# A change to a kernel

A Trainium2 kernel in raw Bass. Each change is traced through the code before it is run; then its result is given, and at the end why.

## The inputs

From the reference program:

~~~python
kernel_name = 'mk_xattn_ffn_d4_seqx_r8_5ffce7'
~~~

The reference program's inputs, by name, type and shape:

~~~text
x: float32 [8, 256, 128]
ctx_1024: float32 [8, 256, 128]
mask_Bx1xSxS2_ik1: int32 [8, 1, 256, 256]
mask_Bx1x1xS2_if1: int32 [8, 1, 1, 256]
mask_1x1xSxS2_fk1: float32 [1, 1, 256, 256]
L0_xattn_igate_kernel: float32 [384, 4]
L0_xattn_igate_bias: float32 [4]
L0_xattn_fgate_kernel: float32 [384, 4]
L0_xattn_fgate_bias: float32 [4]
L0_xattn_rms_scale: float32 [32]
L0_ffn_clip_x: float32 [1]
L0_ffn_clip_down: float32 [1]
L0_ffn_w_gate: float32 [352, 128]
L0_ffn_w_up: float32 [352, 128]
L0_ffn_w_down: float32 [128, 352]
L1_xattn_W_out: float32 [128, 128]
L1_xattn_b_out: float32 [128]
L1_ffn_w_gate: float32 [384, 128]
L1_ffn_w_up: float32 [384, 128]
L1_ffn_w_down: float32 [128, 384]
L2_xattn_Wv: float32 [8, 8]
L2_xattn_Wk: float32 [8, 8]
L2_xattn_Wq: float32 [8, 8]
L2_xattn_Wo: float32 [128, 128]
L2_xattn_bo: float32 [128]
L2_ffn_Wqkv: float32 [6, 128, 3072]
L2_ffn_q_scale: float32 [6, 64]
L2_ffn_k_scale: float32 [6, 64]
L2_ffn_Wo: float32 [6, 1024, 128]
L2_ffn_ln_g: float32 [6, 128]
L2_ffn_ln_b: float32 [6, 128]
L2_ffn_W1: float32 [6, 128, 682]
L2_ffn_b1: float32 [6, 682]
L2_ffn_W2: float32 [6, 341, 128]
L2_ffn_b2: float32 [6, 128]
L3_xattn_wq: float32 [128, 128]
L3_xattn_bq: float32 [128]
L3_xattn_wk: float32 [128, 128]
L3_xattn_bk: float32 [128]
L3_xattn_wv: float32 [128, 128]
L3_xattn_bv: float32 [128]
L3_xattn_wo: float32 [128, 128]
L3_xattn_bo: float32 [128]
L3_ffn_ln1_w: float32 [128]
L3_ffn_ln1_b: float32 [128]
L3_ffn_ln2_w: float32 [128]
L3_ffn_ln2_b: float32 [128]
L3_ffn_conv_w: float32 [128, 1, 3]
L3_ffn_attn_w: float32 [128, 384]
L3_ffn_proj_w: float32 [128, 128]
L3_ffn_router_w: float32 [128, 4]
L3_ffn_expert_wv: float32 [4, 128, 1024]
L3_ffn_expert_proj: float32 [4, 512, 128]
~~~

## The kernel

This version passes the check below. Parts that the changes do not touch are left out, as marked.

~~~python
from contextlib import ExitStack
import numpy as np
import concourse.bass as bass
from concourse import mybir
ALU = mybir.AluOpType
ACT = mybir.ActivationFunctionType
F32 = mybir.dt.float32
BF16 = mybir.dt.bfloat16
I32 = mybir.dt.int32
AX = mybir.AxisListType
P = 128
B, S, E = 8, 256, 128
# ... lines 13 to 17 left out
class Steps:
    def __init__(self, eng, sem, base=0):
        self.eng, self.sem, self.base, self.n = eng, sem, base, 0
    def then(self, ins):
        self.n += 1
        ins.then_inc(self.sem, 1)
        self.eng.wait_ge(self.sem, self.base + self.n)
# ... lines 25 to 28 left out
def run_stage(nc, names, body):
    with ExitStack() as ctx:
        handles = [ctx.enter_context(nc.semaphore(f"{n}_{nc.next_id()}")) for n in names]
        body(*handles)
        nums = sorted(h.num for h in handles)
        first = nums[0]
        for n, after in zip(nums, nums[1:] + [None]):
            if after != n + 1:
                nc.gpsimd.sem_clear(range(first, n + 1))
                first = after
        nc.all_engine_barrier()
# ... lines 40 to 66 left out
def layer_norm(nc, C, HT, gain=None, shift=None, src=None):
    src = C.XT if src is None else src
# ... lines 69 to 160 left out
def mlstm_gates(nc, C, G):
    def body(loaded, projected, u_split, exp_ready, own, w_ready, softplus_ready, lf_ready, lf_turned, cs_ready, cs_turned, M_ready, M_turned, m_ready, floor_ready):
        with ExitStack() as s:
# ... lines 164 to 179 left out
            GV = bankG[:, 0:NT * 2 * L0_NH].rearrange("p (t g) -> p t g", t=NT)
# ... lines 181 to 274 left out
def mlstm_heads(nc, C, G):
    NH, HD = L0_NH, L0_HD
# ... lines 277 to 281 left out
            sel = sb("sel", [NH, NH, P])
# ... lines 283 to 286 left out
            VA = sb("VA", [P, 2, NH, HD + 1])
# ... lines 288 to 303 left out
                    def values(h):
                        pe.wait_ge(c_ready, b * NH + (h + 1))
                        nc.tensor.matmul(bankO[:, h * 33:(h + 1) * 33], cT[:, h, 0:P], VA[:, 0, h, :], start=True, stop=True, skip_group_check=True)
                        nc.tensor.matmul(bankO[:, (4 + h) * 33:(5 + h) * 33], cT[:, h, P:2 * P], VA[:, 0, h, :], start=True, stop=False, skip_group_check=True)
                        return nc.tensor.matmul(bankO[:, (4 + h) * 33:(5 + h) * 33], cT[:, h, 2 * P:3 * P], VA[:, 1, h, :], start=False, stop=True, skip_group_check=True)
# ... lines 309 to 386 left out
    G = Core()
    with ExitStack() as s:
        sb = sbuf(nc, s)
        G.query_exponent = sb("query_exponent", [L0_NH, TOK])
        G.em_col, G.key_factor, G.query_factor, G.key_exponent = (sb(n, [P, NT * L0_NH]) for n in ("em_col", "key_factor", "query_factor", "key_exponent"))
# ... lines 392 to 529 left out
            mx, am, mt, rem = sb("mx", [P, 1]), sb("am", [P, 1]), sb("mt", [P, 3]), sb("rem", [P, 1])
# ... lines 531 to 570 left out
        sb = sbuf(nc, s)
# ... lines 572 to 578 left out
NH, HD = 16, 8
NG = NH // 2
STACK = [(0, 3, 0, 0), (3, 2, 1, 0), (5, 1, 2, 0)]
ROWS = 6 * HD
def split_parts(nc, C, A, QT, KT):
    def body(hi, rest1, mid, rest2, lo, stored):
        with ExitStack() as s:
            sb = sbuf(nc, s)
            parts = sb("parts", [P, 2, 3, TOK], BF16)
# ... lines 588 to 590 left out
            def _(act):
                for n, src in enumerate((QT, KT)):
                    nc.scalar.activation(parts[:, n, 0, :], src[:, :], ACT.Copy).then_inc(hi, 1)
                for n in range(2):
                    act.wait_ge(rest1, n + 1)
                    nc.scalar.activation(parts[:, n, 1, :], rest[:, n, :], ACT.Copy).then_inc(mid, 1)
                for n in range(2):
                    act.wait_ge(rest2, n + 1)
                    nc.scalar.activation(parts[:, n, 2, :], rest[:, n, :], ACT.Copy).then_inc(lo, 1)
            @block.vector
            def _(dve):
                for n, src in enumerate((QT, KT)):
                    dve.wait_ge(hi, n + 1)
                    nc.vector.tensor_tensor(rest[:, n, :], src[:, :], parts[:, n, 0, :], ALU.subtract).then_inc(rest1, 1)
                for n in range(2):
                    dve.wait_ge(mid, n + 1)
                    nc.vector.tensor_tensor(rest[:, n, :], rest[:, n, :], parts[:, n, 1, :], ALU.subtract).then_inc(rest2, 1)
            @block.sync
            def _(sp):
                for k, done in enumerate((hi, mid, lo)):
                    for n in range(2):
                        sp.wait_ge(done, n + 1)
                        sp.dma_start(C.qk_parts[n, k, :, :], parts[:, n, k, :]).then_inc(stored, 16)
                sp.wait_ge(stored, 96)
# ... lines 615 to 814 stand in the diff
            sb = sbuf(nc, s)
            mi = sb("mi", [P, B, 2, S], I32)
            wo_rows = sb("wo_rows", [P, E])
            block = s.enter_context(nc.Block())
            @block.sync
            def _(sp):
                sp.dma_start(mi[:, :, :, :], C.i["mask_Bx1xSxS2_ik1"].rearrange("b o (t p) k -> p (b o) t k", p=P)).then_inc(loaded, 16)
                sp.dma_start(wo_rows[:, :], C.i["L1_xattn_W_out"]).then_inc(loaded, 16)
                sp.dma_start(A.bo_t[:, :], C.i["L1_xattn_b_out"].unsqueeze(1)).then_inc(loaded, 16)
# ... lines 824 to 847 left out
def l1_xattn(nc, C):
    layer_norm(nc, C, C.HT)
    split_parts(nc, C, None, C.HT, C.CT)
    A = Core()
    with ExitStack() as s:
        sb = sbuf(nc, s)
        A.MQ, A.MK = sb("MQ", [P, B, 2, S], BF16), sb("MK", [P, B, 2, S], BF16)
        A.wo_t, A.bo_t = sb("wo_t", [P, E]), sb("bo_t", [P, 1])
        VA = sb("VA", [P, NT, NH * (HD + 1)])
        A.VA, A.VA4 = VA, VA[:, :, :].rearrange("p n (h e) -> p n h e", h=NH)
        l1_prepare(nc, C, A)
        A.wo, A.bo = A.wo_t[:, :], A.bo_t[:, :]
        A.scale = float(E) ** -0.5
        A.key_mask = None
        MQf, MKf = A.MQ[:, :, :, :].rearrange("p b t s -> p (b t s)"), A.MK[:, :, :, :].rearrange("p b t s -> p (b t s)")
        A.masks = [(lambda b: MQf[:, bass.ds(b * (2 * S), 2 * S)], lambda b: MKf[:, bass.ds(b * (2 * S), 2 * S)])]
# ... lines 864 to 896 left out
def l2_prepare(nc, C, A):
    def body(loaded, spread, rep_ready, rep_kept, mask_made, stored, own):
        with ExitStack() as s:
# ... lines 900 to 920 left out
            def _(dve):
                dve.wait_ge(loaded, 16 * 7)
                nc.vector.tensor_scalar(mb[:, :], mi[:, :], 0, -1e20, ALU.is_equal, ALU.mult).then_inc(mask_made, 1)
                for n in range(3):
                    last = nc.vector.tensor_copy(w8r[:, n, :, :], w8[:, n, :].unsqueeze(1).to_broadcast([HD, NH, HD]))
# ... lines 926 to 933 left out
            def _(pe):
# ... lines 935 to 937 left out
                nc.tensor.transpose(C.ps[0][:, P:2 * P], wo_rows[:, :], C.ident[:, :]).then_inc(rep_ready, 1)
    run_stage(nc, ["loaded", "spread", "rep_ready", "rep_kept", "mask_made", "stored", "own"], body)
def l2_xattn(nc, C):
    layer_norm(nc, C, C.HT)
    A = Core()
    with ExitStack() as s:
        sb = sbuf(nc, s)
        A.bd = sb("bd", [P, 3, P])
        A.wo_t, A.bo_t = sb("wo_t", [P, E]), sb("bo_t", [P, 1])
        VA = sb("VA", [P, NT, NH * (HD + 1)])
        A.VA, A.VA4 = VA, VA[:, :, :].rearrange("p n (h e) -> p n h e", h=NH)
        l2_prepare(nc, C, A)
        A.w = {"q": A.bd[:, 0, :], "k": A.bd[:, 1, :], "v": A.bd[:, 2, :]}
        A.qk_bias = {"q": (0.0, 1.0), "k": (0.0, 1.0)}
        A.v_bias = None
        with ExitStack() as s2:
            A.QT, A.KT = sbuf(nc, s2)("QT", [P, TOK]), sbuf(nc, s2)("KT", [P, TOK])
            project_qkv(nc, C, A, None)
# ... lines 956 to 962 stand in the diff
    def body(loaded, made, turned, own):
        with ExitStack() as s:
            sb = sbuf(nc, s)
            mf, r = sb("mf", [P, 2, S]), sb("mr", [P, 2, S])
            block = s.enter_context(nc.Block())
            @block.sync
            def _(sp):
# ... lines 970 to 972 left out
                for n, name in enumerate("qko"):
                    sp.dma_start(A.bt[:, n:n + 1], C.i[f"L3_xattn_b{name}"].unsqueeze(1)).then_inc(loaded, 16)
                sp.dma_start(A.v_bias[:, :], C.i["L3_xattn_bv"].unsqueeze(0).to_broadcast([P, E])).then_inc(loaded, 16)
# ... lines 976 to 997 left out
def l3_xattn(nc, C):
    layer_norm(nc, C, C.HT)
    A = Core()
    with ExitStack() as s:
        sb = sbuf(nc, s)
        A.wt, A.bt, A.v_bias = sb("w_qkvo", [P, 4, E]), sb("b_qko", [P, 3]), sb("v_bias", [P, E])
        A.MQ, A.MK = sb("MQ3", [P, 3, 2, S], BF16), sb("MK3", [P, 3, 2, S], BF16)
        VA = sb("VA", [P, NT, NH * (HD + 1)])
        A.VA, A.VA4 = VA, VA[:, :, :].rearrange("p n (h e) -> p n h e", h=NH)
        l3x_prepare(nc, C, A)
        A.w = {"q": A.wt[:, 0, :], "k": A.wt[:, 1, :], "v": A.wt[:, 2, :]}
        A.qk_bias = {"q": (A.bt[:, 0:1], float(HD) ** -0.5), "k": (A.bt[:, 1:2], 1.0)}
# ... lines 1010 to 1013 left out
        A.wo, A.bo = A.wt[:, 3, :], A.bt[:, 2:3]
        A.scale = 1.0
        A.key_mask = None
        A.masks = [(lambda b, k=k: A.MQ[:, k, :, :].rearrange("p t s -> p (t s)"), lambda b, k=k: A.MK[:, k, :, :].rearrange("p t s -> p (t s)")) for k in range(3)]
# ... lines 1018 to 1059 left out
def l1_ffn_body(nc, C, F):
    N3 = 3 * TOK
    def body(xmax, spread, x_ready, gu_ready, gu_kept, sig_in, sig_out, o_int, y_ready, added, own):
        with ExitStack() as s:
            sb = sbuf(nc, s)
            U, G, SG = sb("U", [P, 3, TOK]), sb("G", [P, 3, TOK]), sb("SG", [P, 3, TOK])
# ... lines 1066 to 1166 left out
KW = WIN + P
# ... lines 1168 to 1170 left out
def local_attention(nc, C, L, layer):
    def body(loaded, tables, xs_ready, f_full, f_free, t1_ready, swapped, t2_ready, n2_summed, n2_ready, root_ready, rot_ready, s_ready, e_ready, x_ready, t_ready, pt_kept, o_ready,
             o_kept, w_full, w_free, v_moved, own_b, own_f, own_a, own_t):
        with ExitStack() as s:
# ... lines 1175 to 1179 left out
            TB = sb("TB", [P, 2, 2, LD])
# ... lines 1181 to 1217 left out
            def _(pe):
# ... lines 1219 to 1265 left out
                def values(u, c, first):
                    J, p = u
                    pe.wait_ge(pt_kept, J * 4 + (c + 1))
                    if not (first and c == 0):
                        pe.wait_ge(o_kept, J * 4 + c)
                    for k in range(4):
                        h = 4 * c + k
                        out = bankO[:, k * (LD + 1):(k + 1) * (LD + 1)]
                        mm = nc.tensor.matmul(out, pO[:, c % 2, k, :], VV[:, p, h, :], start=True, stop=(p == 0), skip_group_check=True)
                        if p == 1:
                            mm = nc.tensor.matmul(out, pP[:, c % 2, k, :], VP[:, h, :], start=False, stop=True, skip_group_check=True)
                    mm.then_inc(o_ready, 1)
# ... lines 1278 to 1285 left out
                def project(J):
                    pe.wait_ge(w_free, J * 3 + 2)
                    for g in range(8):
                        mm = nc.tensor.matmul(bankW[:, 0:P], Wo[:, g, :], oT[:, g, :], start=(g == 0), stop=(g == 7))
                    mm.then_inc(w_full, 1)
                def steps(bk, fr, batches, moved, first=False, before=True):
# ... lines 1292 to 1310 left out
                    values(bk, 1, False)
                    scores(bk, 3, moved)
                    turn_p(bk, 2)
                    turn_o(bk, 0, not before)
# ... lines 1315 to 1325 stand in the diff
                with pe.Fori(1, B - 1) as b:
                    steps((b * 2, 0), (b * 2 + 1, 1), b + 1, None)
                    steps((b * 2 + 1, 1), (b * 2 + 2, 0), b + 2, b + 1)
                steps((2 * B - 2, 0), (2 * B - 1, 1), B, None)
                steps((2 * B - 1, 1), None, None, B)
                project(2 * B - 1)
            @block.vector
            def _(dve):
# ... lines 1334 to 1336 left out
                nc.vector.memset(lnb[:, :], 0.5 * SH * float(np.log(2.0))).then_inc(own_t, 1)
                dve.wait_ge(loaded, 16 * 12)
                for p in range(2):
                    nc.vector.tensor_tensor(TA[:, p, :, :], base[:, 0, p, :, :], scl[:, :, :], ALU.mult)
                    last = nc.vector.tensor_tensor(TB[:, p, :, :], base[:, 1, p, :, :], scw[:, :, :], ALU.mult)
                last.then_inc(tables, 1)
                def shift(b, first):
# ... lines 1344 to 1346 left out
                    nc.vector.tensor_copy(xs[64:P, 1:S], C.XT[64:P, bass.ds(b * S, S - 1)]).then_inc(xs_ready, 1)
                def front_a(u, half):
                    J, p = u
                    H = slice(HH * half, HH * half + HH)
                    dve.wait_ge(f_free, J * FRONT_ROUNDS + (2 * half + 2))
                    nc.vector.tensor_reduce(n2[:, half, :, :], sq[:, :, H, :], AX.X, ALU.add).then_inc(n2_summed, 1)
                    nc.vector.tensor_tensor(t1[:, :, H, :], qk[:, :, H, :], TA[:, p, :, :].unsqueeze(2).to_broadcast([P, 2, HH, LD]), ALU.mult).then_inc(t1_ready, 1)
                    dve.wait_ge(n2_summed, J * 2 + (half + 1))
                    nc.vector.tensor_scalar(n2[:, half, :, :], n2[:, half, :, :], 1e-24, None, ALU.max).then_inc(n2_ready, 1)
                def front_scale(u, half, st):
                    J, p = u
                    H = slice(HH * half, HH * half + HH)
                    x = rt[:, half, :, :]
                    dve.wait_ge(root_ready, J * 2 + (half + 1))
                    dve.wait_ge(n2_ready, J * 2 + (half + 1))
                    st.then(nc.vector.tensor_tensor(x, n2[:, half, :, :], ry2[:, half, :, :], ALU.mult))
                    st.then(nc.vector.tensor_scalar(x, x, -0.5, 1.5, ALU.mult, ALU.add))
                    st.then(nc.vector.tensor_tensor(x, x, ry[:, half, :, :], ALU.mult))
                    dve.wait_ge(t2_ready, J * 2 + (half + 1))
                    nc.vector.tensor_tensor(t1[:, :, H, :], t1[:, :, H, :], x.unsqueeze(3).to_broadcast([P, 2, HH, LD]), ALU.mult).then_inc(rot_ready, 1)
                def centre(u, c, st):
# ... lines 1368 to 1373 left out
                    for hh in range(2):
                        last = nc.vector.tensor_tensor(e[:, c % 2, hh, :, :], v[:, hh, :, :], mx[:, c % 2, hh, :].unsqueeze(2).to_broadcast([P, 2, KW]), ALU.subtract)
                    last.then_inc(e_ready, 1)
                def normalise(u, c, st):
                    J, p = u
                    dve.wait_ge(o_ready, J * 4 + (c + 1))
                    v = bankO[:, 0:4 * (LD + 1)].rearrange("p (k d) -> p k d", k=4)
                    st.then(nc.vector.reciprocal(rec[:, :], v[:, :, LD]))
                    nc.vector.tensor_tensor(ob[:, 4 * c:4 * c + 4, :], v[:, :, 0:LD], rec[:, :].unsqueeze(2).to_broadcast([P, 4, LD]), ALU.mult).then_inc(o_kept, 1)
                def residual(J):
                    dve.wait_ge(w_full, J * 3 + 3)
                    x = C.XT[:, bass.ds(J * P, P)] if not isinstance(J, int) else C.XT[:, J * P:(J + 1) * P]
                    nc.vector.tensor_tensor(x, x, bankW[:, 0:P], ALU.add).then_inc(w_free, 1)
                def steps(bk, fr, batch=None, first=False, prev=True):
# ... lines 1388 to 1400 left out
                    if fr is not None:
                        front_a(fr, 0)
                    if prev:
                        residual(bk[0] - 1)
                    normalise(bk, 0, sb_)
# ... lines 1406 to 1415 stand in the diff
                        front_scale(fr, 1, st)
                    assert sb_.n == 8
                dve.wait_ge(tables, 1)
                steps(None, (0, 0), 0, True)
# ... lines 1420 to 1446 left out
            def _(act):
                nc.scalar.preload_act_table_set(LN_EXP)
                act.wait_ge(own_t, 1)
                def keep_front(u, r, first):
# ... lines 1451 to 1468 left out
                    else:
                        kind, half = r % 2, (r - 6) // 2
                        G = slice(4 * half, 4 * half + 4)
# ... lines 1472 to 1480 left out
                def weights(u, c):
                    J, p = u
                    act.wait_ge(e_ready, J * 4 + (c + 1))
                    v = e[:, c % 2, :, :, :].rearrange("p a x k -> p (a x k)")
                    nc.scalar.activation(v, v, ACT.Exp, scale=8.0).then_inc(x_ready, 1)
# ... lines 1486 to 1497 left out
                def steps(bk, fr, first=False):
# ... lines 1499 to 1515 left out
                    if fr is not None:
                        root(fr, 0)
                    f(2)
                    weights(bk, 2)
                    f(3)
                    keep_p(bk, 2)
                    keep_o(bk, 0)
# ... lines 1523 to 1534 stand in the diff
                    steps((b * 2 + 1, 1), (b * 2 + 2, 0))
                steps((2 * B - 2, 0), (2 * B - 1, 1))
                steps((2 * B - 1, 1), None)
    run_stage(nc, ["loaded", "tables", "xs_ready", "f_full", "f_free", "t1_ready", "swapped", "t2_ready", "n2_summed", "n2_ready", "root_ready", "rot_ready", "s_ready", "e_ready", "x_ready", "t_ready",
                   "pt_kept", "o_ready", "o_kept", "w_full", "w_free", "v_moved", "own_b", "own_f", "own_a", "own_t"], body)
def geglu_prepare(nc, C, L, layer):
    def body(loaded):
        with nc.Block() as block:
            @block.sync
            def _(sp):
                one = lambda name: C.i[f"L2_ffn_{name}"][bass.ds(layer, 1)]
                sp.dma_start(L.W1[:, :], one("W1").rearrange("o p n -> p (o n)")).then_inc(loaded, 16)
                for t, (i0, n) in enumerate(FIT):
                    sp.dma_start(L.W2[0:n, t, :], one("W2")[:, i0:i0 + n, :].rearrange("o p n -> p (o n)")).then_inc(loaded, 16)
                    for a in range(2):
                        sp.dma_start(L.b1[0:n, a, t:t + 1], one("b1")[:, a * FI + i0:a * FI + i0 + n].rearrange("o p -> p o")).then_inc(loaded, 16)
                for k, name in enumerate(("b2", "ln_g", "ln_b")):
                    sp.dma_start(L.cols[:, k:k + 1], one(name).rearrange("o p -> p o")).then_inc(loaded, 16)
                sp.wait_ge(loaded, 16 * 13)
            @block.vector
            def _(dve):
                v = lambda t: t[64:P, :].rearrange("p (b s) -> p b s", b=B)
                nc.vector.memset(v(L.XS)[:, :, 0:1], 0.0)
                nc.vector.tensor_copy(L.XS[0:64, :], C.XT[0:64, :])
                nc.vector.tensor_copy(v(L.XS)[:, :, 1:S], v(C.XT)[:, :, 0:S - 1])
# ... lines 1560 to 1607 left out
        sb = sbuf(nc, s)
# ... lines 1609 to 1613 left out
        layer_norm(nc, C, C.XT, src=L.X0)
# ... lines 1615 to 1620 left out
def keep_input(nc, C, X0, columns=()):
    def body(kept, loaded):
        with nc.Block() as block:
            @block.sync
            def _(sp):
                for dst, src in columns:
                    sp.dma_start(dst, src.unsqueeze(1)).then_inc(loaded, 16)
                if columns:
                    sp.wait_ge(loaded, 16 * len(columns))
            @block.vector
            def _(dve):
                nc.vector.tensor_copy(X0[:, :], C.XT[:, :]).then_inc(kept, 1)
    run_stage(nc, ["kept", "loaded"], body)
def add_input(nc, C, X0):
    def body(added):
        with nc.Block() as block:
            @block.vector
            def _(dve):
                nc.vector.tensor_tensor(C.XT[:, :], C.XT[:, :], X0[:, :], ALU.add).then_inc(added, 1)
    run_stage(nc, ["added"], body)
def rotary_tables():
    half = np.arange(0, LD, 2, dtype=np.float32)
# ... lines 1643 to 1836 left out
def l3_ffn(nc, C):
    with ExitStack() as s0:
# ... lines 1839 to 1841 left out
        layer_norm(nc, C, C.XT, src=X0)
        layer_norm(nc, C, C.HT, gain=cols[:, 0:1], shift=cols[:, 1:2])
        A = Core()
        with ExitStack() as s:
# ... lines 1846 to 1849 left out
            VA = sb("VA", [P, NT, NH * (HD + 1)])
# ... lines 1851 to 1860 left out
        layer_norm(nc, C, C.HT, gain=cols[:, 2:3], shift=cols[:, 3:4])
# ... lines 1862 to 1873 left out
def causal_masks():
    hidden = np.where(np.arange(S)[None, :] > np.arange(S)[:, None], NEG, 0.0)
    rows = lambda m: np.ascontiguousarray(m.reshape(2, P, S).transpose(1, 0, 2))
    return rows(hidden), rows(hidden.T)
def program(nc, ins, consts, out, stages):
    C = Core()
    C.i, C.c, C.out = ins, consts, out
    with ExitStack() as ctx:
        def sb(name, shape, dt=F32):
            return ctx.enter_context(nc.sbuf_tensor(name, shape, dt))
        C.psum = ctx.enter_context(nc.psum_tensor("psum", [P, 8, 512], F32))
        C.ps = [C.psum[:, n, :] for n in range(8)]
        C.ident = sb("ident", [P, P])
        C.identb = sb("identb", [P, P], BF16)
        C.mean_w = sb("mean_w", [P, P])
        C.eps = sb("eps", [P, 1])
        C.one = sb("one", [P, 1])
        C.XT = sb("XT", [P, TOK])
        C.CT = sb("CT", [P, TOK])
        C.CN = sb("CN", [P, NT, E])
        C.HT = sb("HT", [P, TOK])
        C.qk_parts = nc.dram_tensor("qk_parts", (2, 3, P, TOK), BF16, kind="Internal").ap()
        C.key_bias = nc.dram_tensor("key_bias", (B, S), BF16, kind="Internal").ap()
        load_inputs(nc, C)
        for stage in stages:
# ... lines 1899 to 1904 stand in the diff
    key, query = np.arange(P)[:, None], np.arange(P)[None, :]
    return {
        "ident": ident, "identb": ident.astype(bf16),
# ... lines 1908 to 1913 stand in the diff
    }
def build(nc, inputs, stages):
    arrays, ins, consts = {}, {}, {}
    for group, values in ((ins, inputs), (consts, constants())):
        for name, a in values.items():
            a = np.ascontiguousarray(a)
# ... lines 1920 to 1928 left out
    arrays, _ = build(nc, {name: np.asarray(a) for name, a in inputs.items()}, range(len(STAGES)))
    r = run_bass_kernel_spmd(nc, [arrays], core_ids=[0])
    return np.asarray(r.results[0]["out_0_dram"])
~~~

## The check

Each version is built for the chip and then run in the instruction-level simulator with its race detector on. The run must end, and the outputs must be finite and agree with the reference within bounds. A version can fail by a data race, a semaphore race, a deadlock, NaN or inf, wrong values, a read of memory that it has not written, or a refusal by the build. The simulator fills memory that was never written with NaN and refuses most reads of bytes that still belong to an earlier tile.

## Change 1, to the kernel above

~~~diff
--- before.py
+++ after.py
@@ -615,200 +615,245 @@
     run_stage(nc, ["hi", "rest1", "mid", "rest2", "lo", "stored"], body)
 def attend(nc, C, A):
     KR = ROWS + (1 if A.key_mask is not None else 0)
-    LOADS = 24 + (2 if A.key_mask is not None else 0)
-    def body(stacked0, stacked1, sel_in, ones_set, v_staged, a_ready, a_max, nm_ready, nm_turned, nm_kept, b_ready, p_ready, pv_done,
-             o_normed, o_turned, oT_kept, y_ready, added, own):
-        stacked = (stacked0, stacked1)
+    LOADS = 4 * sum(n for _, n, _, _ in STACK) + (2 if A.key_mask is not None else 0)
+    VW = 32
+    HG = NG // 2
+    def body(stacked00, stacked01, stacked10, stacked11, consts_in, ones_set, v_staged, a_ready, a_max, nm_ready, nm_turned, nm_kept, b_ready, p_ready, pv_done,
+             o_kept, o_placed, o_normed, inverted, y_ready, added, own):
+        stacked = ((stacked00, stacked01), (stacked10, stacked11))
         with ExitStack() as s:
             sb = sbuf(nc, s)
             QS, KS = sb("QS", [P, 2, NG, S], BF16), sb("KS", [P, 2, NG, S], BF16)
             sel = sb("selm", [P, NH, P], BF16)
-            VB = sb("VB", [P, 2, 2, NH, HD + 1])
+            place = sb("place", [P, 4, 2, P])
+            VB = sb("VB", [P, 2, 2, NH, VW])
             mx = sb("mx", [P, 2, NH])
             nm = sb("nm", [P, 2, 2, 4, NH], BF16)
             nr = sb("nr", [P, 2, NH])
             NMT = sb("NMT", [P, 2, S], BF16)
             PT = sb("PT", [P, 2, 2, 2, S])
-            rec = sb("rec", [P, 2, NH])
-            o = sb("oatt", [P, 2, NH, HD])
+            OH = sb("o_heads", [P, 2, 2, S])
+            rec = sb("rec", [P, S])
             oT = sb("oT", [P, S])
             block = s.enter_context(nc.Block())
             bankA = C.ps[0:2]
-            bankB = (C.ps[2:4], C.ps[4:6])
+            bankB = (C.psum[:, 2:4, :], C.psum[:, 4:6, :])
             bankO, bankT = C.ps[6], C.ps[7]
             NMP = bankA[0][:, 0:S // 2].bitcast(BF16)
-            O = bankO[:, 0:288].rearrange("p (t h e) -> p t h e", t=2, h=NH)
             @block.sync
             def _(sp):
                 for r in (0, 64):
-                    sp.dma_start(sel[r:r + 48, :, :], C.c["max_rows"]).then_inc(sel_in, 16)
+                    sp.dma_start(sel[r:r + 48, :, :], C.c["max_rows"]).then_inc(consts_in, 16)
+                sp.dma_start(place[:, :, :, :], C.c["head_places"]).then_inc(consts_in, 16)
                 sp.wait_ge(ones_set, 2)
-                def load(t, p):
+                def load(t, p, half):
+                    done = stacked[p][half]
+                    G = slice(half * HG, half * HG + HG)
                     for s0, n, qp, kp in STACK:
                         for hh in range(2):
-                            src = C.qk_parts[0, qp, :, bass.ds(t * S, S)].rearrange("(g x d) t -> x d g t", x=2, d=HD)[hh]
+                            rows = slice(64 * hh + HD * s0, 64 * hh + HD * (s0 + n))
+                            parts = lambda w: C.qk_parts[w, :, :, bass.ds(t * S, S)].rearrange("k (g x d) t -> x k d g t", x=2, d=HD)[hh][:, :, G, :]
                             for k in range(n):
-                                r = 64 * hh + HD * (s0 + k)
-                                sp.dma_start(QS[r:r + HD, p, :, :], src).then_inc(stacked[p], 16)
-                                srck = C.qk_parts[1, kp + k, :, bass.ds(t * S, S)].rearrange("(g x d) t -> x d g t", x=2, d=HD)[hh]
-                                sp.dma_start(KS[r:r + HD, p, :, :], srck).then_inc(stacked[p], 16)
+                                sp.dma_start(QS[rows.start + HD * k:rows.start + HD * (k + 1), p, G, :], parts(0)[qp]).then_inc(done, 16)
+                                sp.dma_start(KS[rows.start + HD * k:rows.start + HD * (k + 1), p, G, :], parts(1)[kp + k]).then_inc(done, 16)
                     if A.key_mask is not None:
                         for hh in range(2):
-                            sp.dma_start(KS[64 * hh + ROWS:64 * hh + ROWS + 1, p, :, :], A.key_mask(t)).then_inc(stacked[p], 16)
+                            sp.dma_start(KS[64 * hh + ROWS:64 * hh + ROWS + 1, p, G, :], A.key_mask(t)).then_inc(done, 16)
                 for p in range(2):
-                    load(p, p)
+                    for half in range(2):
+                        load(p, p, half)
                 with sp.Fori(0, B // 2 - 1) as i:
                     for p in range(2):
-                        sp.wait_ge(b_ready, i * 16 + 8 * (p + 1))
-                        load(i * 2 + (2 + p), p)
+                        for half in range(2):
+                            sp.wait_ge(b_ready, i * 16 + (8 * p + 4 * half + 4))
+                            load(i * 2 + (2 + p), p, half)
             @block.gpsimd
             def _(pool):
+                def stage(n, p):
+                    for t in range(2):
+                        nc.gpsimd.tensor_copy(VB[:, p, t, :, 0:HD + 1], A.VA[:, bass.ds(n * 2 + t, 1), :].rearrange("p o (h e) -> p (o h) e", h=NH)).then_inc(v_staged, 1)
+                pool.wait_ge(ones_set, 2)
                 for p in range(2):
-                    nc.gpsimd.tensor_copy(VB[:, p, :, :, :].rearrange("p t h e -> p t (h e)"), A.VA[:, 2 * p:2 * p + 2, :]).then_inc(v_staged, 1)
+                    stage(p, p)
                 with pool.Fori(0, B // 2 - 1) as i:
                     for p in range(2):
                         pool.wait_ge(pv_done, i * 16 + 8 * (p + 1))
-                        nc.gpsimd.tensor_copy(VB[:, p, :, :, :].rearrange("p t h e -> p t (h e)"), A.VA[:, bass.ds(i * 4 + (4 + 2 * p), 2), :]).then_inc(v_staged, 1)
+                        stage(i * 2 + (2 + p), p)
             @block.tensor
             def _(pe):
-                pe.wait_ge(sel_in, 32)
+                pe.wait_ge(consts_in, 48)
                 NM = len(A.masks) if A.masks else 0
-                with pe.Fori(0, B // 2) as i:
-                    def pass_a(p, h):
-                        if not (p == 0 and h < 2):
-                            pe.wait_ge(a_max, i * 32 + (16 * p + h - 1))
-                        r = slice(64 * (h % 2), 64 * (h % 2) + KR)
+                def pass_a(n, p, h):
+                    if h % (2 * HG) == 0:
+                        half = h // (2 * HG)
+                        pe.wait_ge(stacked[p][half], loads_due(n, p))
+                    if not (isinstance(n, int) and n == 0 and h < 2):
+                        pe.wait_ge(a_max, n * NH + (h - 1))
+                    r = slice(64 * (h % 2), 64 * (h % 2) + KR)
+                    for t in range(2):
+                        out = bankA[h % 2][:, t * S:(t + 1) * S]
+                        mm = nc.tensor.matmul(out, QS[r, p, h // 2, t * P:(t + 1) * P], KS[r, p, h // 2, :], start=(t == 0), stop=(NM == 0), skip_group_check=True)
+                    for k in range(NM):
+                        mm = nc.tensor.matmul(bankA[h % 2][:, :], C.identb[:, :], A.masks[k][0](n), start=False, stop=(k == NM - 1), skip_group_check=True)
+                    mm.then_inc(a_ready, 1)
+                def loads_due(n, p):
+                    return (n - p) * (8 * LOADS) + 16 * LOADS
+                def pass_b(n, p, sl):
+                    if not (isinstance(n, int) and n == 0 and sl < 2):
+                        pe.wait_ge(p_ready, n * 8 + (sl - 1))
+                    for x in range(2):
+                        h = 2 * sl + x
+                        r = slice(64 * x, 64 * x + KR)
+                        bank = bankB[sl % 2][:, x, :]
                         for t in range(2):
-                            out = bankA[h % 2][:, t * S:(t + 1) * S]
-                            mm = nc.tensor.matmul(out, QS[r, p, h // 2, t * P:(t + 1) * P], KS[r, p, h // 2, :], start=(t == 0), stop=(NM == 0), skip_group_check=True)
+                            nc.tensor.matmul(bank[:, t * S:(t + 1) * S], KS[r, p, sl, t * P:(t + 1) * P], QS[r, p, sl, :], start=(t == 0), stop=False, skip_group_check=True)
                         for k in range(NM):
-                            mm = nc.tensor.matmul(bankA[h % 2][:, :], C.identb[:, :], A.masks[k][0](i * 2 + p), start=False, stop=(k == NM - 1), skip_group_check=True)
-                        mm.then_inc(a_ready, 1)
-                    def pass_b(p, sl):
-                        if sl >= 2:
-                            pe.wait_ge(p_ready, i * 16 + (8 * p + sl - 1))
+                            nc.tensor.matmul(bank, C.identb[:, :], A.masks[k][1](n), start=False, stop=False, skip_group_check=True)
+                        for t in range(2):
+                            mm = nc.tensor.matmul(bank[:, t * S:(t + 1) * S], sel[64 * x:64 * x + 48, h, :], NMT[64 * x:64 * x + 48, p, :], start=False, stop=True, skip_group_check=True)
+                    mm.then_inc(b_ready, 1)
+                def values(n, p, sl):
+                    pe.wait_ge(p_ready, n * 8 + (sl + 1))
+                    if sl == 0:
+                        pe.wait_ge(v_staged, n * 2 + 2)
+                    if sl % 4 == 0 and not (isinstance(n, int) and n == 0 and sl == 0):
+                        pe.wait_ge(o_kept, n * 2 + sl // 4)
+                    for kt in range(2):
                         for x in range(2):
                             h = 2 * sl + x
-                            r = slice(64 * x, 64 * x + KR)
-                            bank = bankB[sl % 2][x]
-                            for t in range(2):
-                                out = bank[:, t * S:(t + 1) * S]
-                                nc.tensor.matmul(out, KS[r, p, sl, t * P:(t + 1) * P], QS[r, p, sl, :], start=(t == 0), stop=False, skip_group_check=True)
-                            for k in range(NM):
-                                nc.tensor.matmul(bank[:, :], C.identb[:, :], A.masks[k][1](i * 2 + p), start=False, stop=False, skip_group_check=True)
-                            for t in range(2):
-                                mm = nc.tensor.matmul(bank[:, t * S:(t + 1) * S], sel[64 * x:64 * x + 48, h, :], NMT[64 * x:64 * x + 48, p, :], start=False, stop=True, skip_group_check=True)
-                        mm.then_inc(b_ready, 1)
-                    def values(p, sl):
-                        pe.wait_ge(p_ready, i * 16 + (8 * p + sl + 1))
-                        for x in range(2):
-                            h = 2 * sl + x
-                            for t in range(2):
-                                for kt in range(2):
-                                    mm = nc.tensor.matmul(bankO[:, t * 144 + h * 9:t * 144 + h * 9 + 9], PT[:, sl % 2, x, kt, t * P:(t + 1) * P], VB[:, p, kt, h, :], start=(kt == 0), stop=(kt == 1), skip_group_check=True)
-                        mm.then_inc(pv_done, 1)
-                    def turn_max(p):
-                        pe.wait_ge(nm_ready, i * 2 + (p + 1))
-                        for t in range(2):
-                            mm = nc.tensor.transpose(NMP[:, t * P:(t + 1) * P], nm[:, t, :, :, :].rearrange("p a k h -> p (a k h)"), C.identb[:, :])
-                        mm.then_inc(nm_turned, 1)
-                        pe.wait_ge(nm_kept, i * 2 + (p + 1))
-                    def turn_out(p):
-                        pe.wait_ge(o_normed, i * 2 + (p + 1))
-                        for t in range(2):
-                            mm = nc.tensor.transpose(bankT[:, t * P:(t + 1) * P], o[:, t, :, :].rearrange("p h d -> p (h d)"), C.ident[:, :])
-                        mm.then_inc(o_turned, 1)
-                    def project(p):
-                        pe.wait_ge(oT_kept, i * 2 + (p + 1))
-                        nc.tensor.matmul(bankT[:, S:2 * S], A.wo, oT[:, :], start=True, stop=True, skip_group_check=True).then_inc(y_ready, 1)
-                    pe.wait_ge(stacked[0], i * (16 * LOADS) + 16 * LOADS)
-                    for h in range(NH):
-                        pass_a(0, h)
-                    turn_max(0)
-                    pe.wait_ge(stacked[1], i * (16 * LOADS) + 16 * LOADS)
-                    pe.wait_ge(v_staged, i * 2 + 1)
+                            out = bankO[VW * (h % 4):VW * (h % 4 + 1), (h // 4 % 2) * S:(h // 4 % 2 + 1) * S]
+                            mm = nc.tensor.matmul(out, VB[:, p, kt, h, :], PT[:, sl % 2, x, kt, :], start=(kt == 0), stop=(kt == 1), skip_group_check=True)
+                    mm.then_inc(pv_done, 1)
+                def turn_max(n):
+                    pe.wait_ge(nm_ready, n + 1)
+                    for t in range(2):
+                        mm = nc.tensor.transpose(NMP[:, t * P:(t + 1) * P], nm[:, t, :, :, :].rearrange("p a k h -> p (a k h)"), C.identb[:, :])
+                    mm.then_inc(nm_turned, 1)
+                def place_out(n):
+                    pe.wait_ge(o_kept, n * 2 + 2)
+                    if not (isinstance(n, int) and n == 0):
+                        pe.wait_ge(added, n)
+                    for k in range(2):
+                        for g in range(4):
+                            mm = nc.tensor.matmul(bankT[:, k * S:(k + 1) * S], place[:, g, k, :], OH[:, g // 2, g % 2, :], start=(g == 0), stop=(g == 3), skip_group_check=True)
+                    mm.then_inc(o_placed, 1)
+                def project(n):
+                    pe.wait_ge(o_normed, n + 1)
+                    nc.tensor.matmul(bankT[:, 0:S], A.wo, oT[:, :], start=True, stop=True, skip_group_check=True).then_inc(y_ready, 1)
+                def batch(n, p, after, before):
+                    pe.wait_ge(nm_kept, n + 1)
                     for sl in range(8):
-                        pass_a(1, 2 * sl)
-                        pass_b(0, sl)
-                        pass_a(1, 2 * sl + 1)
+                        pass_b(n, p, sl)
+                        if after is not None:
+                            pass_a(after, 1 - p, 2 * sl)
+                            pass_a(after, 1 - p, 2 * sl + 1)
+                        if sl == 1 and before:
+                            place_out(n - 1)
+                        if sl == 3 and before:
+                            project(n - 1)
                         if sl >= 1:
-                            values(0, sl - 1)
-                    values(0, 7)
-                    turn_max(1)
-                    turn_out(0)
-                    pe.wait_ge(v_staged, i * 2 + 2)
-                    for sl in range(8):
-                        pass_b(1, sl)
-                        if sl == 2:
-                            project(0)
-                        if sl >= 1:
-                            values(1, sl - 1)
-                    values(1, 7)
-                    turn_out(1)
-                    project(1)
+                            values(n, p, sl - 1)
+                    values(n, p, 7)
+                    if after is not None:
+                        turn_max(after)
+                for h in range(NH):
+                    pass_a(0, 0, h)
+                turn_max(0)
+                batch(0, 0, 1, False)
+                batch(1, 1, 2, True)
+                with pe.Fori(1, B // 2 - 1) as i:
+                    batch(i * 2, 0, i * 2 + 1, True)
+                    batch(i * 2 + 1, 1, i * 2 + 2, True)
+                batch(B - 2, 0, B - 1, True)
+                batch(B - 1, 1, None, True)
+                place_out(B - 1)
+                project(B - 1)
             @block.vector
             def _(dve):
                 nc.vector.memset(QS[32:64, :, :, :], 1.0)
                 nc.vector.memset(QS[96:128, :, :, :], 1.0).then_inc(ones_set, 1)
+                nc.vector.memset(VB[:, :, :, :, :], 0.0)
                 nc.vector.memset(KS[32:64, :, :, :], 1.0)
                 nc.vector.memset(KS[96:128, :, :, :], 1.0).then_inc(ones_set, 1)
                 nc.vector.memset(nm[:, :, :, :, :], 0.0)
-                with dve.Fori(0, B // 2) as i:
-                    st = Steps(dve, own, i * 12)
-                    def maxima(p):
-                        for h in range(NH):
-                            dve.wait_ge(a_ready, i * 32 + (16 * p + h + 1))
-                            nc.vector.tensor_reduce(mx[:, :, h], bankA[h % 2][:, :].rearrange("p (t k) -> p t k", t=2), AX.X, ALU.max).then_inc(a_max, 1)
-                        dve.wait_ge(a_max, i * 32 + 16 * (p + 1))
-                        st.then(nc.vector.tensor_scalar(nm[:, :, 0, 0, :], mx[:, :, :], -1.0, None, ALU.mult))
-                        st.then(nc.vector.scalar_tensor_tensor(nr[:, :, :], mx[:, :, :], -1.0, nm[:, :, 0, 0, :], ALU.mult, ALU.subtract))
-                        st.then(nc.vector.tensor_copy(nm[:, :, 0, 1, :], nr[:, :, :]))
-                        st.then(nc.vector.tensor_tensor(nr[:, :, :], nr[:, :, :], nm[:, :, 0, 1, :], ALU.subtract))
-                        st.then(nc.vector.tensor_copy(nm[:, :, 0, 2, :], nr[:, :, :]))
-                        nc.vector.tensor_copy(nm[:, :, 1, 0:3, :], nm[:, :, 0, 0:3, :]).then_inc(nm_ready, 1)
-                    def normalise(p):
-                        dve.wait_ge(pv_done, i * 16 + 8 * (p + 1))
-                        st.then(nc.vector.reciprocal(rec[:, :, :], O[:, :, :, HD]))
-                        nc.vector.tensor_tensor(o[:, :, :, :].rearrange("p t h d -> p (t h) d"), O[:, :, :, 0:HD].rearrange("p t h d -> p (t h) d"),
-                                                rec[:, :, :].rearrange("p t h -> p (t h)").unsqueeze(2).to_broadcast([P, 2 * NH, HD]), ALU.mult).then_inc(o_normed, 1)
-                    def residual(p):
-                        dve.wait_ge(y_ready, i * 2 + (p + 1))
-                        x = C.XT[:, bass.ds(i * (2 * S) + p * S, S)]
-                        nc.vector.scalar_tensor_tensor(x, bankT[:, S:2 * S], A.bo, x, ALU.add, ALU.add).then_inc(added, 1)
-                    maxima(0)
-                    maxima(1)
-                    normalise(0)
-                    residual(0)
-                    normalise(1)
-                    residual(1)
-                    assert st.n == 12, st.n
+                def maximum(n, h):
+                    dve.wait_ge(a_ready, n * NH + (h + 1))
+                    nc.vector.tensor_reduce(mx[:, :, h], bankA[h % 2][:, :].rearrange("p (t k) -> p t k", t=2), AX.X, ALU.max).then_inc(a_max, 1)
+                def split_max(n):
+                    dve.wait_ge(a_max, n * NH + NH)
+                    st = Steps(dve, own, n * 5)
+                    st.then(nc.vector.tensor_scalar(nm[:, :, 0, 0, :], mx[:, :, :], -1.0, None, ALU.mult))
+                    st.then(nc.vector.scalar_tensor_tensor(nr[:, :, :], mx[:, :, :], -1.0, nm[:, :, 0, 0, :], ALU.mult, ALU.subtract))
+                    st.then(nc.vector.tensor_copy(nm[:, :, 0, 1, :], nr[:, :, :]))
+                    st.then(nc.vector.tensor_tensor(nr[:, :, :], nr[:, :, :], nm[:, :, 0, 1, :], ALU.subtract))
+                    st.then(nc.vector.tensor_copy(nm[:, :, 0, 2, :], nr[:, :, :]))
+                    nc.vector.tensor_copy(nm[:, :, 1, 0:3, :], nm[:, :, 0, 0:3, :]).then_inc(nm_ready, 1)
+                def normalise(n):
+                    dve.wait_ge(o_placed, n + 1)
+                    nc.vector.reciprocal(rec[:, :], bankT[:, S:2 * S]).then_inc(inverted, 1)
+                    dve.wait_ge(inverted, n + 1)
+                    nc.vector.tensor_tensor(oT[:, :], bankT[:, 0:S], rec[:, :], ALU.mult).then_inc(o_normed, 1)
+                def residual(n):
+                    dve.wait_ge(y_ready, n + 1)
+                    x = C.XT[:, bass.ds(n * S, S)]
+                    nc.vector.scalar_tensor_tensor(x, bankT[:, 0:S], A.bo, x, ALU.add, ALU.add).then_inc(added, 1)
+                def batch(n, after, before):
+                    for sl in range(8):
+                        if after is not None:
+                            maximum(after, 2 * sl)
+                            maximum(after, 2 * sl + 1)
+                        if sl == 2 and before:
+                            normalise(n - 1)
+                        if sl == 4 and before:
+                            residual(n - 1)
+                    if after is not None:
+                        split_max(after)
+                for h in range(NH):
+                    maximum(0, h)
+                split_max(0)
+                batch(0, 1, False)
+                batch(1, 2, True)
+                with dve.Fori(1, B // 2 - 1) as i:
+                    batch(i * 2, i * 2 + 1, True)
+                    batch(i * 2 + 1, i * 2 + 2, True)
+                batch(B - 2, B - 1, True)
+                batch(B - 1, None, True)
+                normalise(B - 1)
+                residual(B - 1)
             @block.scalar
             def _(act):
                 nc.scalar.preload_act_table_set(LN_EXP)
-                with act.Fori(0, B // 2) as i:
-                    def keep_max(p):
-                        act.wait_ge(nm_turned, i * 2 + (p + 1))
-                        nc.scalar.activation(NMT[:, p, :], NMP, ACT.Copy).then_inc(nm_kept, 1)
-                    def weights(p, sl):
-                        act.wait_ge(b_ready, i * 16 + (8 * p + sl + 1))
-                        if sl >= 2:
-                            act.wait_ge(pv_done, i * 16 + (8 * p + sl - 1))
-                        for x in range(2):
-                            last = nc.scalar.activation(PT[:, sl % 2, x, :, :].rearrange("p t s -> p (t s)"), bankB[sl % 2][x][:, :], ACT.Exp, scale=A.scale)
-                        last.then_inc(p_ready, 1)
-                    def keep_out(p):
-                        act.wait_ge(o_turned, i * 2 + (p + 1))
-                        nc.scalar.activation(oT[:, :], bankT[:, 0:S], ACT.Copy).then_inc(oT_kept, 1)
-                    keep_max(0)
+                def keep_max(n, p):
+                    act.wait_ge(nm_turned, n + 1)
+                    nc.scalar.activation(NMT[:, p, :], NMP, ACT.Copy).then_inc(nm_kept, 1)
+                def weights(n, sl):
+                    act.wait_ge(b_ready, n * 8 + (sl + 1))
+                    if not (isinstance(n, int) and n == 0 and sl < 2):
+                        act.wait_ge(pv_done, n * 8 + (sl - 1))
+                    nc.scalar.activation(PT[:, sl % 2, :, :, :].rearrange("p x t s -> p x (t s)"), bankB[sl % 2], ACT.Exp, scale=A.scale).then_inc(p_ready, 1)
+                def keep_out(n, half):
+                    act.wait_ge(pv_done, n * 8 + (4 * half + 4))
+                    if half == 0 and not (isinstance(n, int) and n == 0):
+                        act.wait_ge(o_placed, n)
+                    nc.scalar.activation(OH[:, half, :, :].rearrange("p g s -> p (g s)"), bankO[:, :], ACT.Copy).then_inc(o_kept, 1)
+                def batch(n, p, after):
                     for sl in range(8):
-                        weights(0, sl)
-                    keep_max(1)
-                    keep_out(0)
-                    for sl in range(8):
-                        weights(1, sl)
-                    keep_out(1)
-    run_stage(nc, ["stacked0", "stacked1", "sel_in", "ones_set", "v_staged", "a_ready", "a_max", "nm_ready", "nm_turned", "nm_kept", "b_ready", "p_ready", "pv_done",
-                   "o_normed", "o_turned", "oT_kept", "y_ready", "added", "own"], body)
+                        weights(n, sl)
+                        if sl == 4:
+                            keep_out(n, 0)
+                    keep_out(n, 1)
+                    if after is not None:
+                        keep_max(after, 1 - p)
+                keep_max(0, 0)
+                batch(0, 0, 1)
+                batch(1, 1, 2)
+                with act.Fori(1, B // 2 - 1) as i:
+                    batch(i * 2, 0, i * 2 + 1)
+                    batch(i * 2 + 1, 1, i * 2 + 2)
+                batch(B - 2, 0, B - 1)
+                batch(B - 1, 1, None)
+    run_stage(nc, ["stacked00", "stacked01", "stacked10", "stacked11", "consts_in", "ones_set", "v_staged", "a_ready", "a_max", "nm_ready", "nm_turned", "nm_kept", "b_ready", "p_ready",
+                   "pv_done", "o_kept", "o_placed", "o_normed", "inverted", "y_ready", "added", "own"], body)
 def l1_prepare(nc, C, A):
     def body(loaded, made, turned, kept, wo_turned):
         with ExitStack() as s:
@@ -956,7 +1001,7 @@
             split_parts(nc, C, A, A.QT, A.KT)
         A.wo, A.bo = A.wo_t[:, :], A.bo_t[:, :]
         A.scale = float(E) ** -0.5
-        A.key_mask = lambda t: C.key_bias[bass.ds(t, 1), :].unsqueeze(1).to_broadcast([1, NG, S])
+        A.key_mask = lambda t: C.key_bias[bass.ds(t, 1), :].unsqueeze(1).to_broadcast([1, NG // 2, S])
         A.masks = None
         attend(nc, C, A)
 def l3x_prepare(nc, C, A):
@@ -1315,11 +1360,11 @@
                     f(4)
                     f(5)
                     values(bk, 2, False)
+                    f(6)
                     turn_p(bk, 3)
+                    f(7)
                     values(bk, 3, False)
-                    f(6)
                     turn_o(bk, 1, False)
-                    f(7)
                 steps(None, (0, 0), 1, None, first=True)
                 steps((0, 0), (1, 1), 1, None, before=False)
                 steps((1, 1), (2, 0), 2, 1)
@@ -1406,10 +1451,10 @@
                     centre(bk, 2, sb_)
                     normalise(bk, 1, sb_)
                     if fr is not None:
-                        front_a(fr, 1)
+                        front_scale(fr, 0, st)
                     centre(bk, 3, sb_)
                     if fr is not None:
-                        front_scale(fr, 0, st)
+                        front_a(fr, 1)
                     normalise(bk, 2, sb_)
                     normalise(bk, 3, sb_)
                     if fr is not None:
@@ -1523,12 +1568,12 @@
                     f(4)
                     weights(bk, 3)
                     f(5)
+                    f(6)
                     keep_p(bk, 3)
+                    f(7)
                     if fr is not None:
                         root(fr, 1)
-                    f(6)
                     keep_o(bk, 1)
-                    f(7)
                 steps(None, (0, 0), True)
                 with act.Fori(0, B - 1) as b:
                     steps((b * 2, 0), (b * 2 + 1, 1))
@@ -1899,6 +1944,13 @@
             stage(nc, C)
         store_output(nc, C, C.XT)
 STAGES = [l0_xattn, l0_ffn, l1_xattn, l1_ffn, l2_xattn, l2_ffn, l3_xattn, l3_ffn]
+def head_places():
+    out = np.zeros((P, 4, 2, P), np.float32)
+    for h in range(NH):
+        row, feature = 32 * (h % 4), HD * h
+        out[row:row + HD, h // 4, 0, feature:feature + HD] = np.eye(HD)
+        out[row + HD, h // 4, 1, feature:feature + HD] = 1.0
+    return out
 def constants():
     ident = np.eye(P, dtype=np.float32)
     bf16 = mybir.dt.np(BF16)
@@ -1908,6 +1960,7 @@
         "causal_kq": np.where(key > query, NEG, 0.0).astype(bf16),
         "rotary": rotary_tables(), "window": window_mask().astype(bf16),
         "rope8": rope_rows(), "causal_q": causal_masks()[0].astype(bf16), "causal_k": causal_masks()[1].astype(bf16),
+        "head_places": head_places(),
         "head_blocks": np.kron(np.eye(NH), np.ones((HD, HD))).astype(np.float32),
         "max_rows": np.ascontiguousarray(np.repeat(np.tile(np.eye(NH), (3, 1))[:, :, None], P, 2).astype(bf16)),
         "head_rows": np.ascontiguousarray(np.repeat(np.eye(L0_NH, dtype=np.float32)[:, :, None], P, 2)),
~~~

### Trace

1. Hunks in order.
- `attend` constants and buffers: `LOADS`, `VW=32`, `HG=4`. `stacked` becomes four semaphores. New are `place`, a 32-wide `VB`, `OH`, and `rec` as [P, S]. `bankB` becomes pairs of banks 2-3 and 4-5.
- sync: half loads. gpsimd: `stage` copies two tiles per batch. tensor: pass_a of batch n+1 is woven into batch n; values go to 32-partition strips of bank 6, then `place_out` and `project` use bank 7. vector and scalar are reordered to match.
- `key_mask` narrows to NG // 2.
- Local attention: f(6) and f(7) move earlier on tensor and scalar; `front_scale(fr, 0)` and `front_a(fr, 1)` swap on vector.
- `head_places` and its constants entry are new.

2. Load counts. STACK sums to n = 6. Each (hh, k) issues two DMAs, so a half has 24 of them, plus 2 with a mask. `LOADS` gives 24 or 26 per half. `loads_due(n, p)`: n=0,p=0 gives 16·LOADS; n=3,p=1 gives 32·LOADS; n=7,p=1 gives 64·LOADS. Generations per (p, half) are 1 + 3 = 4, which agrees. Can two generations share a count? The next load waits `b_ready` for n·8+4·half+4, and that pass_b comes after the pass_a that waited for the full count. That closes it.

3. Overwrite of QS/KS. Half 0 is groups 0..3, read by heads 0..7 in pass_a and slots 0..3 in pass_b. b_ready = 8n+4 means slot 3 has completed. The Trainium skill's TensorE page states that matmuls complete in program order, so pass_a(n), issued a batch earlier, is also done. The mask destination `KS[..., p, G, :]` is [1, 4, S] and the new broadcast is [1, 4, S]. The source `[:, :, G, :][qp]` is [8, 4, S], matching its destination.

4. VB. Columns 9..31 come only from `memset(VB, 0.0)`, placed before the KS memset that carries the second `ones_set`. The vector queue is strict FIFO, and pool waits for 2 before staging. Columns 0..8 take `VA` as [P, 16, 9]: o has stride 144 = 16·9, so the merge is regular. `v_staged` reaches 2 per batch and values wait n·2+2. Restaging waits pv_done 8(n+1), the last read of that parity.

5. bankA. pass_a(n, h) waits a_max 16n+h−1. For n=1,h=0 that is 15, so head 14 of batch 0 has been read. For h=1 it is 16, head 15. Can pass_a overwrite NMP before scalar copies it? turn_max(n) is followed by batch(n), which starts with `nm_kept, n + 1`; only then does pass_a(n+1, 0) write bank 0. turn_max itself waits nm_ready, after all maxima.

6. nm, mx and own. `split_max(n)` has five Steps, base 5n; n=7 waits 36..40. Rewriting nm for n+1 needs a_ready of n+1, and those matmuls follow turn_max(n). mx is last read in Steps instruction 2, which is waited for. No gap.

7. bankB and PT. pass_b(n, sl) waits p_ready 8n+sl−1: for n=1,sl=0 that is 7, weights(0,6), same parity. weights(n, sl) waits pv_done 8n+sl−1, values two slots back. The single Exp reads [P, 2, 512] across two banks; the Trainium skill's advanced page allows an instruction to read several PSUM banks. Output is 1024 fp32 of PT per partition, equal in shape.

8. bankO. Head h writes partitions 32(h%4)..+31 and columns (h//4%2)·256. Is accumulation broken by the kt-outer loop, with two open groups in one bank? Heads 2sl and 2sl+1 lie in different quadrants, and the Trainium skill's PSUM page makes groups in different quadrants independent. Head 4's start clears quadrant 0's bits only after head 0 has finished, and clears no data. Different column tiles may share a bank. M=32 at starts 0/32/64/96 is legal. Eight heads cover all 128 partitions and 512 columns, so `keep_out` reads nothing unwritten.

9. bankO reuse. values sl=0 waits o_kept 2n, sl=4 waits 2n+1. keep_out(n,0) runs after weights(n,4) and waits pv_done 8n+4, i.e. values(n,3), issued at slot 4. PE at slot 5 issues pass_b(5), needing p_ready 8n+4, already present; then values(4) waits o_kept, which scalar can give. No cycle. keep_out(n,1) waits 8n+8, and the next write waits 2n+2.

10. OH and placement. keep_out(n,0) waits o_placed n, so place_out(n−1) has read OH. Half 1 follows it on the same queue. `place[:, g, 0]` maps row 32(h%4)+d to feature 8h+d; `place[:, g, 1]` maps row +8 to eight features; `OH[:, g // 2, g % 2]` matches g = h//4. Denominators are positive sums on all 128 features, so reciprocal is finite. `consts_in` 48 counts three DMAs.

11. bankT. place_out(n) waits added n, so residual(n−1), which follows both normalise reads, is done. project(n) overwrites columns 0:S after o_normed n+1. k=1's start clears bits only after k=0's four matmuls. oT of n is read by project(n) before place_out(n+1), on which normalise(n+1) waits. The reciprocal's read-back is guarded by `inverted`. Each vector instruction takes one PSUM tensor.

12. Cross-engine order inside a middle batch, n=4. PE slot 1: pass_a(5, 2..3), place_out(3), values(0). Slot 2: pass_a(5, 4..5). DVE: maxima 4, 5, then normalise(3), needing o_placed 4, present. PE slot 3: pass_a 6 needs a_max 80+5 and pass_a 7 needs 80+6, both given before normalise; then project(3) waits o_normed 4. DVE maxima 6..9, residual(3), y_ready 4. pass_a 8, 9 need 87 and 88, met. place_out(3) needs added 3, from DVE's previous batch, and o_kept 8, from ACT's. No cycle. Fori gives n = 2..5; then 6, 7, and the tail place_out(7) needs o_kept 16 and added 7, supplied by residual(6).

13. Space: attend holds 48896 bytes against 34944 before; the whole-token tensors add 8192 each, well below the limit.

14. Local attention. Does DVE deadlock in front_scale(0) before centre 3? root(fr, 0) is before f(2) on scalar and needs only front_a(0). The producer of t2_ready is left out. The scalar queue then reaches weights(3), which needs centre 3, which no longer needs front_a(1). PE f(6) presumably needs rot_ready of half 0, now earlier. turn_p(3) needs weights(3), before scalar's f(5). values(3) needs normalise 2, whose values(2) is earlier. PE and scalar keep the same order 4, 5, 6, 7.

15. Could scalar's f(6) overwrite data that scores(3) reads? It follows weights(3), which waited e_ready, hence s_ready. front_a(1) is still before scalar's root(fr, 1). `st` and `sb_` counts keep their own order. The body of f and the gpsimd code are left out.

16. No fault was found. The riskiest new access is the rewrite of bankO at slot 4 while scalar copies the first half; `pe.wait_ge(o_kept, n * 2 + sl // 4)` closes it. What remains is the unprinted front-round code. The forecast is a pass.

Verdict before the run: it passes the check (chance of passing: 82 in 100).

### Result

The version passed the check.

## Why change 1 passed

A near version deadlocked:

~~~text
DeadlockException: Deadlock detected!
simulate(): machine quiescent with 22 timeline(s) still parked — deadlock:
  core 0 I-18751: parked on SemWait { wait: SyncWait { sync_type: semaphore, id: 194, ant_name: Some("b_ready_2038"), wait_mode: sem_ge_reg, wait_value: None, wait_reg: Some("SP_tmp_2324") }, receive_overhead_ns: 0 }
  core 0 I-18778: parked on SemWait { wait: SyncWait { sync_type: semaphore, id: 196, ant_name: Some("pv_done_2040"), wait_mode: sem_ge_reg, wait_value: None, wait_reg: Some("Pool_tmp_2517") }, receive_overhead_ns: 8 }
[cut]
~~~

From that version to this one:

~~~diff
--- before.py
+++ after.py
@@ -620,5 +620,5 @@
     HG = NG // 2
     def body(stacked00, stacked01, stacked10, stacked11, consts_in, ones_set, v_staged, a_ready, a_max, nm_ready, nm_turned, nm_kept, b_ready, p_ready, pv_done,
-             o_kept, o_placed, o_normed, y_ready, added, own):
+             o_kept, o_placed, o_normed, inverted, y_ready, added, own):
         stacked = ((stacked00, stacked01), (stacked10, stacked11))
         with ExitStack() as s:
@@ -782,5 +782,5 @@
                 def split_max(n):
                     dve.wait_ge(a_max, n * NH + NH)
-                    st = Steps(dve, own, n * 6)
+                    st = Steps(dve, own, n * 5)
                     st.then(nc.vector.tensor_scalar(nm[:, :, 0, 0, :], mx[:, :, :], -1.0, None, ALU.mult))
                     st.then(nc.vector.scalar_tensor_tensor(nr[:, :, :], mx[:, :, :], -1.0, nm[:, :, 0, 0, :], ALU.mult, ALU.subtract))
@@ -791,6 +791,6 @@
                 def normalise(n):
                     dve.wait_ge(o_placed, n + 1)
-                    nc.vector.reciprocal(rec[:, :], bankT[:, S:2 * S]).then_inc(own, 1)
-                    dve.wait_ge(own, n * 6 + 12)
+                    nc.vector.reciprocal(rec[:, :], bankT[:, S:2 * S]).then_inc(inverted, 1)
+                    dve.wait_ge(inverted, n + 1)
                     nc.vector.tensor_tensor(oT[:, :], bankT[:, 0:S], rec[:, :], ALU.mult).then_inc(o_normed, 1)
                 def residual(n):
@@ -854,5 +854,5 @@
                 batch(B - 1, 1, None)
     run_stage(nc, ["stacked00", "stacked01", "stacked10", "stacked11", "consts_in", "ones_set", "v_staged", "a_ready", "a_max", "nm_ready", "nm_turned", "nm_kept", "b_ready", "p_ready",
-                   "pv_done", "o_kept", "o_placed", "o_normed", "y_ready", "added", "own"], body)
+                   "pv_done", "o_kept", "o_placed", "o_normed", "inverted", "y_ready", "added", "own"], body)
 def l1_prepare(nc, C, A):
     def body(loaded, made, turned, kept, wo_turned):
~~~

The easiest place to break is the vector engine's own step counting, because `normalise(n - 1)` now falls between the calls of `split_max`. `split_max(n)` makes exactly five `Steps` increments of `own`, and `st = Steps(dve, own, n * 5)` expects five per batch. Batch 0 ends at 5, and batch 1 waits 6 to 10. The reciprocal has its own semaphore: it raises `inverted`, and `dve.wait_ge(inverted, n + 1)` meets its single increment per batch.

The near version counted six per batch on one semaphore. `batch(0, 1, False)` runs no `normalise`, so before `split_max(1)` `own` stands at 5. Its first step raises it to 6, while base `n * 6` makes the wait 7. The vector queue stops there. `nm_ready` never reaches 2, the tensor engine parks in `turn_max(1)`, and `b_ready` and `pv_done` stay at 8. The message shows SP parked on `b_ready` and Pool on `pv_done`, likely the waits for 12 and 16. The vector wait itself is not in the printed part.

Had that wait passed, `normalise(0)` would also have been short: 5 + 5 + 1 = 11 against `n * 6 + 12` = 12 (not run). The rule comes from the code: where only one queue raises a semaphore, a wait on it in that queue must not exceed what was incremented before it there.

On a chip. No chip run of this version is shown, and a pass in the simulator leaves that open.

The trace in hindsight. The forecast was right. Step 6 decided it by counting five steps with base 5n and waits 36 to 40 for n=7; step 11 adds that `inverted` guards the reciprocal. Step 12 closes the cross-engine cycle.



Steps 14 and 15 rested on left-out lines, among them the body of `root`, the producer of `t2_ready`, the body of `f`, and the start of `centre`, from which "hence s_ready" is inferred. The pass settles those doubts for the simulator run. Step 16 named the `bankO` rewrite as the riskiest access, whereas the near version's fault lay in the `own` count, which step 6 had closed.

To carry over. When a software pipeline moves one stage past another on the same engine and both increment one semaphore, recount every wait in the new issue order, above all in the first batch, where a stage is skipped.
